# Rescheduling the final expert tiles (transposes, contractions, weighing) and reordering the closing LayerNorm work on ScalarE and VectorE

A Trainium2 kernel in raw Bass, reviewed for correctness before it was run.

## The reference

~~~python
import numpy as np
import jax
import jax.numpy as jnp
def _softmax(x, axis=-1):
    return jax.nn.softmax(x, axis=axis)
def _gelu(x):
    return jax.nn.gelu(x, approximate=True)
def _silu(x):
    return jax.nn.silu(x)
def _sigmoid(x):
    return jax.nn.sigmoid(x)
def _layernorm(x, axis=-1, eps=1e-05):
    m = jnp.mean(x, axis=axis, keepdims=True)
    v = jnp.var(x, axis=axis, keepdims=True)
    return (x - m) / jnp.sqrt(v + eps)
def _scatter_add(tgt, idx, src, axis=0):
    return tgt.at[idx].add(src)
def _segment_sum(src, seg, n):
    return jax.ops.segment_sum(src, seg, n)
kernel_name = 'mk_seq_postln_d1_jaxref_r8_83b021'
def setup_inputs(seed: int=0):
    np.random.seed(seed)
    _w = jnp.asarray
    def _L0_attn_setup():
        import jax, jax.numpy as jnp
        import numpy as np
        B, S, D = (4, 256, 128)
        def _xavier(key, shape):
            bound = float(np.sqrt(6.0 / (shape[0] + shape[1])))
            return jax.random.uniform(key, shape, dtype=jnp.float32, minval=-bound, maxval=bound)
        key = jax.random.key(seed)
        k0, k1, k2, k3 = jax.random.split(key, 4)
        return {'embeddings': jax.random.normal(k0, (B, S, D), dtype=jnp.float32), 'W_Q': _xavier(k1, (D, D)), 'W_K': _xavier(k2, (D, D)), 'W_V': _xavier(k3, (D, D))}
    _L0_attn_in = _L0_attn_setup()
    def _L0_ffn_setup():
        import jax, jax.numpy as jnp
        import numpy as np
        TOP_K = 2
        TEMP = 0.9
        EPS = 1e-05
        B, S, D, F, E = (2, 256, 128, 512, 8)
        def _moe_forward(x, gate_w, gate_b, w1, b1, w2, b2, ln_g, ln_b):
            logits = (x @ gate_w + gate_b) / TEMP
            topk_vals, topk_idx = jax.lax.top_k(logits, TOP_K)
            keep = jax.nn.one_hot(topk_idx, E, dtype=jnp.bool_).any(-2)
            masked = jnp.where(keep, logits, -jnp.inf)
            gate_probs = jax.nn.softmax(masked, axis=-1)
            h = jnp.einsum('bsd,edf->bsef', x, w1) + b1
            h = jax.nn.gelu(h, approximate=False)
            expert_out = jnp.einsum('bsef,efd->bsed', h, w2) + b2
            out = jnp.einsum('bse,bsed->bsd', gate_probs, expert_out)
            mu = out.mean(-1, keepdims=True)
            var = out.var(-1, keepdims=True)
            out = (out - mu) / jnp.sqrt(var + EPS) * ln_g + ln_b
            return out
        key = jax.random.key(seed)
        ks = jax.random.split(key, 4)
        scale_in = 1.0 / np.sqrt(D)
        scale_ff = 1.0 / np.sqrt(F)
        return {'x': jax.random.normal(ks[0], (B, S, D), jnp.float32), 'gate_w': jax.random.normal(ks[1], (D, E), jnp.float32) * scale_in, 'gate_b': jnp.zeros((E,), jnp.float32), 'w1': jax.random.normal(ks[2], (E, D, F), jnp.float32) * scale_in, 'b1': jnp.zeros((E, F), jnp.float32), 'w2': jax.random.normal(ks[3], (E, F, D), jnp.float32) * scale_ff, 'b2': jnp.zeros((E, D), jnp.float32), 'ln_g': jnp.ones((D,), jnp.float32), 'ln_b': jnp.zeros((D,), jnp.float32)}
    _L0_ffn_in = _L0_ffn_setup()
    _d = {'L0_attn_embeddings': _L0_attn_in['embeddings'], 'L0_attn_W_Q': _L0_attn_in['W_Q'], 'L0_attn_W_K': _L0_attn_in['W_K'], 'L0_attn_W_V': _L0_attn_in['W_V'], 'L0_ffn_gate_w': _L0_ffn_in['gate_w'], 'L0_ffn_gate_b': _L0_ffn_in['gate_b'], 'L0_ffn_w1': _L0_ffn_in['w1'], 'L0_ffn_b1': _L0_ffn_in['b1'], 'L0_ffn_w2': _L0_ffn_in['w2'], 'L0_ffn_b2': _L0_ffn_in['b2'], 'L0_ffn_ln_g': _L0_ffn_in['ln_g'], 'L0_ffn_ln_b': _L0_ffn_in['ln_b']}
    _x0 = _d['L0_attn_embeddings']
    _d['L0_attn_embeddings'] = jax.random.normal(jax.random.fold_in(jax.random.key(seed), 1), (8, 512, 128), dtype=_x0.dtype)
    del _x0
    return _d
def reference(L0_attn_embeddings, L0_attn_W_Q, L0_attn_W_K, L0_attn_W_V, L0_ffn_gate_w, L0_ffn_gate_b, L0_ffn_w1, L0_ffn_b1, L0_ffn_w2, L0_ffn_b2, L0_ffn_ln_g, L0_ffn_ln_b):
    def _L0_attn_ref(embeddings, W_Q, W_K, W_V):
        import jax, jax.numpy as jnp
        import numpy as np
        B, S, D = (4, 256, 128)
        def _xavier(key, shape):
            bound = float(np.sqrt(6.0 / (shape[0] + shape[1])))
            return jax.random.uniform(key, shape, dtype=jnp.float32, minval=-bound, maxval=bound)
        _, seq_len, d = embeddings.shape
        Q = embeddings @ W_Q
        K = embeddings @ W_K
        V = embeddings @ W_V
        scale = 1.0 / jnp.sqrt(jnp.float32(d))
        scores = jnp.einsum('bqd,bkd->bqk', Q, K) * scale
        causal = jnp.tril(jnp.ones((seq_len, seq_len), dtype=bool))
        scores = jnp.where(causal[None, :, :], scores, -jnp.inf)
        probs = jax.nn.softmax(scores, axis=-1)
        return jnp.einsum('bqk,bkd->bqd', probs, V)
    def _L0_ffn_ref(x, gate_w, gate_b, w1, b1, w2, b2, ln_g, ln_b):
        import jax, jax.numpy as jnp
        import numpy as np
        TOP_K = 2
        TEMP = 0.9
        EPS = 1e-05
        B, S, D, F, E = (2, 256, 128, 512, 8)
        def _moe_forward(x, gate_w, gate_b, w1, b1, w2, b2, ln_g, ln_b):
            logits = (x @ gate_w + gate_b) / TEMP
            topk_vals, topk_idx = jax.lax.top_k(logits, TOP_K)
            keep = jax.nn.one_hot(topk_idx, E, dtype=jnp.bool_).any(-2)
            masked = jnp.where(keep, logits, -jnp.inf)
            gate_probs = jax.nn.softmax(masked, axis=-1)
            h = jnp.einsum('bsd,edf->bsef', x, w1) + b1
            h = jax.nn.gelu(h, approximate=False)
            expert_out = jnp.einsum('bsef,efd->bsed', h, w2) + b2
            out = jnp.einsum('bse,bsed->bsd', gate_probs, expert_out)
            mu = out.mean(-1, keepdims=True)
            var = out.var(-1, keepdims=True)
            out = (out - mu) / jnp.sqrt(var + EPS) * ln_g + ln_b
            return out
        return _moe_forward(x, gate_w, gate_b, w1, b1, w2, b2, ln_g, ln_b)
    x = L0_attn_embeddings
    x = _layernorm(x + _L0_attn_ref(x, L0_attn_W_Q, L0_attn_W_K, L0_attn_W_V), axis=-1)
    x = _layernorm(x + _L0_ffn_ref(x, L0_ffn_gate_w, L0_ffn_gate_b, L0_ffn_w1, L0_ffn_b1, L0_ffn_w2, L0_ffn_b2, L0_ffn_ln_g, L0_ffn_ln_b), axis=-1)
    return x
_drawn_inputs = setup_inputs
def setup_inputs(seed=0):
    import zlib
    import numpy as np
    out = dict(_drawn_inputs(seed))
    spreads = {'L0_ffn_gate_b': (0.0, 0.1),
     'L0_ffn_b1': (0.0, 0.1),
     'L0_ffn_b2': (0.0, 0.1),
     'L0_ffn_ln_g': (1.0, 0.2),
     'L0_ffn_ln_b': (0.0, 0.1)}
    factors = {}
    for name, (base, spread) in spreads.items():
        noise = np.random.default_rng([zlib.crc32(name.encode()), seed]).standard_normal(out[name].shape)
        drawn = base * np.exp(spread * noise) if base else spread * noise
        out[name] = jnp.asarray(drawn.astype(out[name].dtype))
    for name, factor in factors.items():
        out[name] = (out[name] * factor).astype(out[name].dtype)
    return out
~~~

## The kernel before

This version passed the check below.

Parts that the change does not touch are left out, as marked.

~~~python
from contextlib import ExitStack
import concourse.bass as bass
from concourse import mybir
F32 = mybir.dt.float32
F16 = mybir.dt.float16
BF16 = mybir.dt.bfloat16
I32 = mybir.dt.int32
U32 = mybir.dt.uint32
U8 = mybir.dt.uint8
ALU = mybir.AluOpType
ACT = mybir.ActivationFunctionType
AX = mybir.AxisListType
P = 128
FIRST = 4
UNROLL = 8
LAG = 4
W1_LAG = 3
AHEAD = 3
W1_AHEAD = 2
TEMPERATURE = 0.9
EPS = 1e-5
BSCALE = 64.0
MASKED = -1e30
RSQRT_MAGIC = float(0x5F3759DF)
def moe_block(nc, emb, W_Q, W_K, W_V, gate_w, gate_b, w1, b1, w2, b2, ln_g, ln_b, out):
    B, S, D = emb.shape
    E, _, F = w1.shape
    TB = S // P
    NT = B * TB
    N = NT * P
    FC = F // P
    TOPK = 2
    SCALE = float(D) ** -0.5
    assert D == P and TB == 4 and E == 8
    PARTS = (4, 6, 7, 8)
    NP = len(PARTS)
    REGION = N + P
    SLOTS = REGION * E + (E - 1) * P
    J = N * TOPK // P + E - 1
    FULL = FIRST * TB * TOPK - (E - 1)
    WHOLE = [b * TB * TOPK + E - 1 for b in PARTS]
    REST = J - FULL
    BODIES = -(-J // UNROLL)
    LAST = J - (BODIES - 1) * UNROLL
    BOUND = FULL // UNROLL
    PADS_IN = BOUND - 1
    BLOCKS = 2 * E - 1
    ROW = D + 2
    GATE, BACK = D, D + 1
    slots = nc.dram_tensor("slots", [SLOTS, ROW], F32, kind="Internal").ap()
    returned = nc.dram_tensor("returned", [TOPK * N + BLOCKS * P, D], F32, kind="Internal").ap()
    ctx = ExitStack()
    with ctx:
        def sb(name, shape, dt=F32):
            return ctx.enter_context(nc.sbuf_tensor(name, shape, dt))
        def sem(name):
            return ctx.enter_context(nc.semaphore(name))
# ... lines 58 to 75 left out
        OFF = [P * i * (i + 1) // 2 for i in range(TB + 1)]
# ... lines 77 to 124 left out
        LO = 32
# ... lines 126 to 130 left out
        RING = 4
# ... lines 132 to 137 left out
        Y_RING = 16
        y = x[:, 0:Y_RING, :]
        EARLY = 4 * TB
# ... lines 141 to 145 left out
        bank = [ctx.enter_context(nc.psum_tensor(f"bank{i}", [P, 512], F32)) for i in range(8)]
# ... lines 147 to 150 left out
        def psT(s):
            return ps_of_step[(s - AHEAD) % 4][:, 0:P]
        def psY(s):
            return ps_of_step[(s + LAG) % 4][:, P:P + D]
        prefix_psum = A1[:, P:P + (TB + 1) * E]
        const_ready = sem("const_ready")
# ... lines 157 to 188 left out
        w1_loaded = [sem(f"w1_loaded{s}") for s in range(UNROLL)]
        first_psum, step_done = sem("first_psum"), sem("step_done")
        slotT_ready, h_ready, y_ready = sem("slotT_ready"), sem("h_ready"), sem("y_ready")
        y_returned = [sem(f"y_returned{s}") for s in range(Y_RING)]
        pair_loaded = [sem(f"pair_loaded{b}") for b in range(B)]
        normed, res_ready = sem("normed"), sem("res_ready")
        aggregated, rooted, scaled = sem("aggregated"), sem("rooted"), sem("scaled")
        late_ready = {b: sem(f"late_ready{b}") for b in (4, 5, 6, 7)}
        stored = sem("stored")
        NCONST, FIRST_CONST = 13 + B, 4
        UNITS = 3
        UNIT = [(0, 1), (2,), (3,)]
        block = ctx.enter_context(nc.Block())
        def xn(t):
            return rows[:, 0, t, 0:D]
        def returns_to(end):
            return [16 * len(range(s, end, Y_RING)) for s in range(Y_RING)]
        LOAD_AT = {b: WHOLE[0] + 15 + b for b in range(4)} | {b: WHOLE[1] + 10 + b for b in (4, 5)}
        LN_B_AT = WHOLE[0] - 3
        FINAL_AT, FINAL_SHARE = WHOLE[0] + 7, 6
        NORM_FROM, NORM_AT, OUT_AT, ROOT_AT = 2 * TB, 55, 67, (52, 65)
        LAST_ACT = TB // 2
        ROOTS = ((0, 4), (0, 6), (4, 6), (6, 7), (6, 7), (7, 8), (7, 8))
        def root_tiles(r):
            return slice(ROOTS[r][0] * TB, ROOTS[r][1] * TB)
        @block.sync
        def _(sp):
            emb_t = emb.rearrange("b (t p) d -> b p t d", p=P)
            def load_x(b):
                sp.dma_start(x[:, b * TB:(b + 1) * TB, :], emb_t[b]).then_inc(x_loaded[b], 16)
            def copy_rows(b):
                tiles = slice(b * TB, (b + 1) * TB)
                sp.wait_ge(xn_ready, b + 1)
                sp.dma_start(rows[:, 1, tiles, 0:D], rows[:, 0, tiles, 0:D]).then_inc(rows_copied[b], 16)
            def fill_pads(e, at):
                sp.dma_start(slots[bass.ds(at, P), :], empty[:, e, :]).then_inc(padded_out, 16)
            def pad_rows():
                sp.wait_ge(pads_known, 1)
                _, at = nc.values_load_multi_w_load_instructions(
                    pad_at[0:1, :], engines=[mybir.EngineType.SP], min_val=0, max_val=SLOTS - P,
                    skip_runtime_bounds_check_because="a region has room for a tile behind its last row")
                return at
            def tile_rows(first, n):
                _, at = nc.values_load_multi_w_load_instructions(
                    row_of[0:1, bass.ds(first, n)], engines=[mybir.EngineType.SP], min_val=0, max_val=SLOTS - P,
                    skip_runtime_bounds_check_because="table_link() computes a tile's first row")
                return at
            def tile_experts(first, n):
                _, e = nc.values_load_multi_w_load_instructions(
                    expert_of[0:1, bass.ds(LAG + first, n)], engines=[mybir.EngineType.SP], min_val=0, max_val=E - 1,
                    skip_runtime_bounds_check_because="table_link() computes 0 .. E - 1")
                return e
            def load_w1(j, e):
                sp.wait_ge(step_done, j - UNROLL + 1)
                sp.dma_start(w1_now[:, j % UNROLL, :], w1[bass.ds(e, 1)].rearrange("a p f -> (a p) f")).then_inc(w1_loaded[j % UNROLL], 16)
            def load_slots(s, at):
# ... lines 245 to 278 left out
            for s, at in enumerate(first_rows):
# ... lines 280 to 285 left out
                load_slots(s, at)
            def body(i):
                tiles = LAST if isinstance(i, int) and i == BODIES - 1 else UNROLL
                at = tile_rows(i * UNROLL, tiles)
# ... lines 290 to 293 left out
                for s in range(tiles):
# ... lines 295 to 308 left out
                    for b, at_j in LOAD_AT.items():
                        if isinstance(i, int) and j == at_j:
                            if b in (0, FIRST):
                                wait_whole(0 if b < FIRST else 1)
                            load_pair(b)
            for i in range(1, BOUND):
# ... lines 315 to 324 left out
            out_p = out.rearrange("b (t p) d -> p (b t) d", p=P)
            sp.wait_ge(res_ready, EARLY // 2)
            sp.dma_start(out_p[:, 0:EARLY, :], pair[:, 1, 0:EARLY, :]).then_inc(stored, 16)
            for b, parts in ((4, 1), (5, 1), (6, 1), (7, 2)):
                sp.wait_ge(late_ready[b], parts)
# ... lines 330 to 332 left out
        def _(pe):
# ... lines 334 to 340 left out
            def project_g(b):
                pe.wait_ge(xT_ready, b + 1)
                nc.tensor.matmul(A0[:], mqk[:], xT[:], start=True, stop=True).then_inc(g_psum, 1)
            def project_v(b):
                pe.wait_ge(g_ready, b + 1)
# ... lines 346 to 409 left out
            def transpose_slots(i, s):
                pe.wait_ge(slot_loaded[s], i * 16 + 16)
                if not isinstance(i, int) or i * UNROLL + s - AHEAD >= LAG + 4:
                    pe.wait_ge(y_ready, i * UNROLL + (s - AHEAD - LAG - 3))
                return nc.tensor.transpose(psT(s), slot_x[:, s, 0:D], ident[:])
            def step(b):
# ... lines 416 to 431 left out
                if b == B - 1:
                    pe.wait_ge(v_ready, B)
                    pe.wait_ge(pT_ready, B * UNITS)
                    for s in range(AHEAD):
                        transpose_slots(0, s).then_inc(first_psum, 1)
                if b:
# ... lines 438 to 447 left out
            pe.wait_ge(wT_ready, 1)
            nc.tensor.matmul(A1[:, 2 * P:3 * P], wqkT[:, 0:P], wqkT[:, P:2 * P], start=True, stop=True).then_inc(m_psum, 1)
            pe.wait_ge(m_ready, 1)
            project_g(0)
# ... lines 452 to 462 left out
            def one_hot(e):
                return by_expert[:].bitcast(U8)[:, bass.ds(e[1], 2 * P)].bitcast(F16)
            def expand(i, s, late):
                pe.wait_ge(slotT_ready, i * UNROLL + (s + 1))
                if late:
                    pe.wait_ge(w1_loaded[s], (i - BOUND) * 16 + 16)
                else:
                    pe.wait_ge(w1_ready, i * UNROLL + (s + 1))
                first = isinstance(i, int) and i == 0
                if not first or s > 2:
                    pe.wait_ge(h_ready, i * UNROLL + (s - 2))
                bank_ = psH_first[s] if first else psH[s % 4]
                for c in range(FC):
                    o, cols = bank_[:, c * P:(c + 1) * P], slice(c * P, (c + 1) * P)
                    m = nc.tensor.matmul(o, w1_now[:, s, cols], slot_xT[:, s % RING, :], start=True, stop=True)
                m.then_inc(step_done, 1)
            def contract(j, s, e):
                pe.wait_ge(h_ready, j + 1)
                if not isinstance(j, int) or j > 3:
                    pe.wait_ge(y_ready, j - 3)
                o = psY(s)
                nc.tensor.matmul(o, one_hot(e), bias[:], start=True, stop=False)
                for c in range(FC):
                    w2_c = w2_all[:].bitcast(U8)[:, 4 * c * D:][:, bass.ds(e[0], 4 * D)].bitcast(F32)
                    m = nc.tensor.matmul(o, h[:, s % RING, c * P:(c + 1) * P], w2_c, start=False, stop=(c == FC - 1))
                return m
            def expert_numbers(first, n):
                _, e = nc.values_load_multi_w_load_instructions(expert_of[0:1, bass.ds(first, n)],
                                                                engines=[mybir.EngineType.PE], min_val=0, max_val=E - 1,
                                                                skip_runtime_bounds_check_because="table_link() computes 0 .. E - 1")
                return [(pe.snap(k * (4 * FC * D)), pe.snap(k * (2 * P))) for k in e]
            def body(i, first=False, late=False, last=False):
                tiles = LAST if last else UNROLL
                e = expert_numbers(i * UNROLL, tiles)
                for s in range(tiles):
                    if s + AHEAD < tiles:
                        transpose_slots(i, s + AHEAD)
                    elif not last:
                        transpose_slots(i + 1, s + AHEAD - UNROLL)
                    if not first or s >= LAG:
                        contract(i * UNROLL + s - LAG, (s - LAG) % UNROLL, e[s])
                    if not first and s == 3:
                        pe.wait_ge(route_read, B)
                    expand(i, s, late)
                    if first and s == 0:
                        prefix_sums(B - 2)
                    if first and s == 2:
                        transpose_xn(B - 1)
                    if first and s == 3:
                        gate(B - 1)
                    if first and s == 5:
                        prefix_sums(B - 1)
            body(0, first=True)
            with pe.Fori(1, BOUND) as i:
                body(i)
            pe.wait_ge(numbers_ready, 2)
            with pe.Fori(BOUND, BODIES - 1) as i:
                body(i, late=True)
            body(BODIES - 1, late=True, last=True)
            e = expert_numbers(J, LAG)
            for s in range(LAG):
                contract(J - LAG + s, (J - LAG + s) % UNROLL, e[s]).then_inc(step_done, 1)
        @block.scalar
        def _(act):
            def copy_g(b):
                act.wait_ge(g_psum, b + 1)
                nc.scalar.activation(gT[:], A0[:], ACT.Copy).then_inc(g_ready, 1)
            def copy_v(b):
                act.wait_ge(v_psum, b + 1)
                nc.scalar.activation(v[:].rearrange("p t d -> p (t d)"), A0[:], ACT.Copy).then_inc(v_ready, 1)
            def copy_xnT(b):
                act.wait_ge(xnT_psum, b + 1)
                nc.scalar.activation(xnT[:], A1[:], ACT.Copy).then_inc(xnT_ready, 1)
            def copy_probsT(b, u):
                act.wait_ge(pT_psum, b * UNITS + (u + 1))
                a, n = OFF[UNIT[u][0]], OFF[UNIT[u][-1] + 1] - OFF[UNIT[u][0]]
                nc.scalar.activation(probsT[:, a:a + n], (T0, T1, T0)[u][:, 0:n], ACT.Copy).then_inc(pT_ready, 1)
# ... lines 540 to 555 left out
            def gate_tanh(b):
                tiles = slice(b * TB, (b + 1) * TB)
                act.wait_ge(gap_ready, b + 1)
                nc.scalar.activation(egap[:, tiles], gap[:, tiles], ACT.Tanh, scale=0.5 / TEMPERATURE).then_inc(egap_ready, 1)
            def step(b):
                if b < B - 1:
# ... lines 562 to 589 left out
            for b in range(B):
                step(b)
            def expert_numbers(first, n):
                _, e = nc.values_load_multi_w_load_instructions(expert_of[0:1, bass.ds(first, n)],
                                                                engines=[mybir.EngineType.Activation], min_val=0, max_val=E - 1,
                                                                skip_runtime_bounds_check_because="table_link() computes 0 .. E - 1")
                return e
            def take_w1(s, e):
                nc.scalar.activation(w1_now[:, s % UNROLL, :], w1_all[:, bass.ds(e, 1), :].rearrange("p a f -> p (a f)"),
                                     ACT.Copy).then_inc(w1_ready, 1)
            def gelu(j, s, first):
                act.wait_ge(step_done, j + 1)
                bank_ = psH_first[s] if isinstance(j, int) and j < UNROLL else psH[s % 4]
                for c in range(FC):
                    cols = slice(c * P, (c + 1) * P)
# ... lines 605 to 607 left out
            def scale_and_shift(k):
                return nc.scalar.activation(pair[:, 1, k, :], pair[:, 0, k, :], ACT.Identity,
                                            bias=sum_shift[:, k:k + 1], scale=sum_rstd[:, k:k + 1])
            def normalise(t, done):
                scale_and_shift(t)
                scale_and_shift(t + 1).then_inc(done, 1)
            def take_root(r):
                act.wait_ge(aggregated, r + 1)
                tiles = root_tiles(r)
                nc.scalar.activation(sum_var[:, tiles].rearrange("p (t a) -> p t a", a=1), sum_moments[:, tiles, 1:2],
                                     ACT.Sqrt, bias=eps[:]).then_inc(rooted, 1)
            def normalise_late(b, r, done, n=TB):
# ... lines 620 to 623 left out
            def body(i, first=False, last=False):
                tiles = LAST if last else UNROLL
                late = isinstance(i, int) and i >= BOUND
                n = tiles + W1_AHEAD if not isinstance(i, int) or i < BOUND - 1 else tiles
                e = expert_numbers(i * UNROLL + LAG, n)
                for s in range(tiles):
                    if not late and s + W1_AHEAD < n:
                        take_w1(s + W1_AHEAD, e[s + W1_AHEAD])
                    gelu(i * UNROLL + s, s, act.snap(e[s] * FC))
                    if first and s == 0:
                        normalise_x(B - 1)
                    if first and s == 2:
                        copy_xnT(B - 1)
                    if first and s == 4:
                        gate_tanh(B - 1)
                    if isinstance(i, int):
                        j = i * UNROLL + s
                        if j in ROOT_AT:
                            take_root(ROOT_AT.index(j))
                        if j in (NORM_AT, OUT_AT):
                            act.wait_ge(scaled, 1 if j == NORM_AT else 2)
                        t = NORM_FROM + 2 * (j - NORM_AT)
                        if NORM_FROM <= t < EARLY:
                            normalise(t, normed)
                        if j >= OUT_AT:
                            normalise(2 * (j - OUT_AT), res_ready)
            act.wait_ge(ew_loaded, 16 * 2 * E)
            act.wait_ge(b1_ready, 1)
            act.wait_ge(numbers_ready, 1)
            for s, e in enumerate(expert_numbers(LAG, W1_AHEAD)):
                take_w1(s, e)
            nc.scalar.activation(unused[:], ones[:, 0:1], ACT.Gelu)
            gate_tanh(B - 2)
            body(0, first=True)
            with act.Fori(1, BOUND - 1) as i:
                body(i)
            for i in range(BOUND - 1, BODIES):
                if i == BOUND:
                    act.wait_ge(numbers_ready, 2)
                body(i, last=(i == BODIES - 1))
            take_root(2)
            for t in range(2 * (J - OUT_AT), EARLY, 2):
                normalise(t, res_ready)
            take_root(3)
            normalise_late(4, 2, late_ready[4])
            normalise_late(5, 2, late_ready[5])
            take_root(4)
            take_root(5)
            normalise_late(6, 4, late_ready[6])
            take_root(6)
            normalise_late(7, 6, late_ready[7], LAST_ACT)
        @block.vector
        def _(dve):
            vec = nc.vector
            def maxima(b, u):
                dve.wait_ge(scores_psum, b * UNITS + (u + 1))
                for i in UNIT[u]:
                    m = vec.reduce_max(negmax[:, b * TB + i:b * TB + i + 1], score[i], AX.X, negate=True)
                m.then_inc(negmax_ready, 1)
            def residual(b):
# ... lines 684 to 692 left out
            def rsqrt_step(i, r, variance, tmp):
# ... lines 694 to 699 left out
                elif i == 3:
                    vec.scalar_tensor_tensor(out=tmp, in0=tmp, scalar=-10.0 / 3.0, in1=tmp, op0=ALU.add, op1=ALU.mult)
                elif i == 4:
                    vec.scalar_tensor_tensor(out=r, in0=tmp, scalar=5.0, in1=r, op0=ALU.add, op1=ALU.mult)
                elif i == 6:
                    vec.scalar_tensor_tensor(out=tmp, in0=tmp, scalar=-0.5 * 0.375 ** 3, in1=variance, op0=ALU.mult, op1=ALU.mult)
                else:
                    vec.scalar_tensor_tensor(out=r, in0=tmp, scalar=1.5 * 0.375, in1=r, op0=ALU.add, op1=ALU.mult)
            def add_ln_b(b):
                x1 = rows[:, 0, b * TB:(b + 1) * TB, 0:D]
                vec.tensor_tensor(x1, x1, lnb[:].rearrange("p (a d) -> p a d", a=1).broadcast_to([P, TB, D]), ALU.add)
            def copy_slots(j, s):
                if isinstance(j, int) and j < AHEAD:
                    dve.wait_ge(first_psum, j + 1)
                else:
                    dve.wait_ge(step_done, j - (AHEAD - 1))
                vec.tensor_copy(slot_back[:, bass.ds(j, 1)], slot_x[:, s % UNROLL, BACK:ROW])
                vec.tensor_copy(slot_gate[:, j % (2 * UNROLL):j % (2 * UNROLL) + 1], slot_x[:, s % UNROLL, GATE:BACK]).then_inc(slot_read, 1)
                vec.tensor_copy(slot_xT[:, s % RING, :], psT(s)).then_inc(slotT_ready, 1)
            def norm_and_choose(b, norm=True, choose=True, route=None, table=False):
                c = b - 1
                ctiles, buf = slice(c * TB, (c + 1) * TB), c % 2
                if norm:
                    dve.wait_ge(attn_read, b + 1)
                    for t in range(TB):
                        vec.bn_stats(stats[:, t, :], z[:, t, :])
                if route is not None:
                    route_link(route, 0)
                if choose:
                    dve.wait_ge(logits_psum, b)
                    vec.tensor_tensor(logits[:], A1[:, 0:TB * E].rearrange("p (t e) -> p t e", t=TB),
# ... lines 731 to 734 left out
                if norm:
                    for t in range(TB):
                        vec.bn_aggr(moments[:, t, :], stats[:, t, :])
                if route is not None:
                    route_link(route, 1)
                if choose:
# ... lines 741 to 745 left out
                if norm:
                    vec.tensor_scalar(var[:].rearrange("p (t a) -> p t a", a=1), moments[:, :, 1:2], EPS, None, ALU.add)
                if route is not None:
                    route_link(route, 2)
                if choose:
# ... lines 751 to 759 left out
                if choose:
                    for k in range(TOPK):
                        vec.tensor_tensor(chosen[:, buf, k, :, :],
                                          expert_id[:].rearrange("p (a e) -> p a e", a=1).broadcast_to([P, TB, E]),
                                          topi[:, :, k:k + 1].broadcast_to([P, TB, E]), ALU.is_equal)
                if route is not None:
                    route_link(route, 3)
                if norm:
                    dve.drain()
                    rsqrt_step(1, rstd[:], var[:], square[:])
                if choose:
                    if not norm:
                        dve.drain()
                    vec.tensor_tensor(both[:, buf, 0:TB, :], chosen[:, buf, 0, :, :], chosen[:, buf, 1, :, :], ALU.add).then_inc(both_ready, 1)
# ... lines 774 to 782 left out
            ROUTE_LINKS = 4
            def route_link(b, q):
# ... lines 785 to 802 left out
                else:
                    vec.tensor_copy(slot_of[:, b, :], slot_f[:])
                    vec.tensor_scalar(rows[:, 1, tiles, GATE], egap[:, tiles], 0.5, 0.5, ALU.mult, ALU.add).then_inc(dispatch_ready, 1)
            ONE_EXPERT = 65536.0
            def tiles_by(n, m):
# ... lines 808 to 838 left out
            def rest_table(q):
# ... lines 840 to 868 left out
                elif q == 10:
                    vec.scalar_tensor_tensor(out=found[:], in0=steps[:], scalar=part_at[:, 0:1], in1=tile_start[:],
                                             op0=ALU.add, op1=ALU.add)
                else:
                    split_found(FULL, REST)
            def step(b):
# ... lines 875 to 884 left out
                if b == 1:
                    norm_and_choose(1, norm=False)
                if b == B - 1:
                    for s in range(AHEAD):
                        copy_slots(s, s)
                norm_and_choose(b, choose=b > 1, route=0 if b == 1 else None, table=b - 2 == FIRST - 1)
            def split_biases():
                dve.wait_ge(bias_loaded, 32)
# ... lines 893 to 902 left out
            vec.memset(expert_up[:, :, E - 1:E], -(E - 1) * ONE_EXPERT)
            vec.memset(eps[:], EPS)
            vec.memset(ones[:], 1.0).then_inc(ones_ready, 1)
            dve.wait_ge(ones_ready, 1)
            for u in range(UNITS):
                maxima(0, u)
            dve.wait_ge(const_ready, NCONST)
            split_biases()
            dve.wait_ge(b1_psum, 1)
            vec.tensor_copy(b1_cols[:], A1[:, 0:E * FC]).then_inc(b1_ready, 1)
            step(0)
            dve.wait_ge(gate_loaded, 32)
            for b in range(1, B):
                step(b)
            def weigh(i, s):
                dve.wait_ge(step_done, i * UNROLL + (s + LAG + 1))
                j = i * UNROLL + s
                if j >= Y_RING:
                    dve.wait_ge(y_returned[j % Y_RING], 16 * (j // Y_RING))
                vec.tensor_scalar(y[:, j % Y_RING, :], psY(s), slot_gate[:, j % (2 * UNROLL):j % (2 * UNROLL) + 1], None, ALU.mult).then_inc(y_ready, 1)
            one = "p (t a) -> p t a"
            def over(row, n):
                return row[:].rearrange("p (a d) -> p a d", a=1).broadcast_to([P, n, D])
            def minus_mean_times_rstd(tiles):
                return vec.scalar_tensor_tensor(out=sum_shift[:, tiles].rearrange(one, a=1), in0=sum_moments[:, tiles, 0:1],
                                                scalar=-1.0, in1=sum_rstd[:, tiles].rearrange(one, a=1),
                                                op0=ALU.mult, op1=ALU.mult)
            def add_pair(b):
                tiles = slice(b * TB, (b + 1) * TB)
                dve.wait_ge(pair_loaded[b], 16 * TOPK)
                vec.tensor_tensor(pair[:, 0, tiles, :], pair[:, 0, tiles, :], pair[:, 1, tiles, :], ALU.add)
            def take_stats(b):
                for t in range(b * TB, (b + 1) * TB):
                    vec.bn_stats(sum_stats[:, t, :], pair[:, 0, t, :])
            def aggregate(b):
                for t in range(b * TB, (b + 1) * TB):
                    m = vec.bn_aggr(sum_moments[:, t, :], sum_stats[:, t, :])
                return m
            def times_g(b):
                z_ = pair[:, 1, b * TB:(b + 1) * TB, :]
                vec.tensor_tensor(z_, z_, over(lng, TB), ALU.mult)
            def plus_x(b):
                tiles = slice(b * TB, (b + 1) * TB)
                vec.tensor_tensor(pair[:, 0, tiles, :], pair[:, 1, tiles, :], rows[:, 0, tiles, 0:D], ALU.add)
            def finish_root(r, shifted=True):
                tiles = root_tiles(r)
                dve.wait_ge(rooted, r + 1)
                m = vec.reciprocal(sum_rstd[:, tiles], sum_var[:, tiles])
                if shifted:
                    dve.drain()
                    m = minus_mean_times_rstd(tiles)
                m.then_inc(scaled, 1)
            def centre_times_g(b):
# ... lines 956 to 965 left out
            HEAD = [("add", 3), ("stats", 4), ("aggregate", 2)]
            FUSED = [("centre", 5), ("rescale", 5), ("stats", 4), ("aggregate", 2)]
            PLAIN = [("scale", 3), ("plus", 3), ("stats", 4), ("aggregate", 2)]
            FINAL = [(what, b, cost) for b in range(4) for what, cost in HEAD]
# ... lines 970 to 975 left out
            def finished_by(j):
                share, n = FINAL_SHARE * (j - FINAL_AT), 0
                while n < len(FINAL) and sum(cost for _, _, cost in FINAL[:n + 1]) <= share:
                    n += 1
                return n
            def final_unit(q):
                what, b, _ = FINAL[q]
# ... lines 983 to 988 left out
                elif what == "aggregate":
                    m = aggregate(b)
                    if (b, again) in ((3, False), (5, False), (5, True)):
                        m.then_inc(aggregated, 1)
                elif what == "centre":
# ... lines 994 to 998 left out
                elif what == "plus":
                    plus_x(b)
                else:
                    finish_root(b)
            def take_moments(b):
                dve.drain()
                take_stats(b)
                dve.drain()
                aggregate(b).then_inc(aggregated, 1)
            def last_steps():
                for q in range(finished_by(J), len(FINAL)):
                    final_unit(q)
                add_pair(6)
                take_moments(6)
                finish_root(2)
                centre_times_g(6)
                finish_root(3)
                dve.drain()
                times_rstd_plus_x(6)
                take_moments(6)
                add_pair(7)
                take_moments(7)
                finish_root(4)
                centre_times_g(7)
                finish_root(5)
                dve.drain()
                times_rstd_plus_x(7)
                take_moments(7)
                finish_root(6)
                dve.drain()
                for t in range(7 * TB + LAST_ACT, 8 * TB):
                    m = vec.tensor_scalar(pair[:, 1, t, :], pair[:, 0, t, :], sum_rstd[:, t:t + 1], sum_shift[:, t:t + 1],
                                          ALU.mult, ALU.add)
                m.then_inc(late_ready[7], 1)
            def body(i, first=False, last=False):
                for s in range(LAST if last else UNROLL):
                    if not last or s + AHEAD < LAST:
                        copy_slots(i * UNROLL + s + AHEAD, s + AHEAD)
                    if s >= LAG:
                        weigh(i, s - LAG)
                    elif not first:
                        weigh(i - 1, s - LAG + UNROLL)
                    if first and s == 3:
                        norm_and_choose(B, norm=False)
                    if first and s in (6, 7):
                        for q in (2 * s - 12, 2 * s - 11):
                            dve.drain()
                            route_link(B - 1, q)
                    if isinstance(i, int) and i == 1:
                        for q in ((0, 1, 2, 3), (4, 5), (6, 7), (8,), (9,), (10, 11), (), ())[s]:
                            dve.drain()
                            rest_table(q)
                    j = i * UNROLL + s
                    if j == LN_B_AT:
                        dve.wait_ge(small_loaded, 32)
                        dve.wait_ge(dispatched[0], 16 * TOPK * FIRST * TB)
                        dve.wait_ge(dispatched[1], 16 * TOPK * (B - FIRST) * TB)
                    if LN_B_AT <= j < LN_B_AT + B:
                        add_ln_b(j - LN_B_AT)
                    if j >= FINAL_AT:
                        for q in range(finished_by(j), finished_by(j + 1)):
                            final_unit(q)
            for q in range(ROUTE_LINKS):
                dve.drain()
                route_link(B - 2, q)
            body(0, first=True)
            for i in range(1, BODIES):
                body(i, last=(i == BODIES - 1))
            for j in range(J - LAG, J):
                weigh(j // UNROLL, j % UNROLL)
            last_steps()
        @block.gpsimd
        def _(pool):
            made = sem("made")
            g_ = nc.gpsimd
            g_.memset(ident[:], 0.0).then_inc(made, 1)
            g_.memset(mask[:], 0.0).then_inc(made, 1)
            pool.wait_ge(made, 2)
            g_.affine_select(out=ident[:], in_=ident[:], compare_op=ALU.not_equal, fill=1.0, base=0,
                             pattern=[[-1, P]], channel_multiplier=1).then_inc(const_ready, 1)
            g_.affine_select(out=mask[:], in_=mask[:], compare_op=ALU.is_ge, fill=MASKED, base=0,
                             pattern=[[-1, P]], channel_multiplier=1).then_inc(const_ready, 1)
            g_.memset(before[:], 1.0).then_inc(const_ready, 1)
            pool.wait_ge(const_ready, 3)
# ... lines 1083 to 1085 left out
            g_.memset(ones_h[:], 1.0).then_inc(const_ready, 1)
            small = dict(channel_multiplier=0, allow_small_or_imprecise_dtypes=True)
            g_.iota(expert_id[:], [[1, E]], base=0, **small).then_inc(const_ready, 1)
            g_.iota(tile_start[:], [[P, REST]], base=0, **small).then_inc(const_ready, 1)
            g_.iota(first_place[:], [[REGION, E]], base=0, **small).then_inc(const_ready, 1)
            for b in range(B):
                g_.iota(rows[:, :, b * TB:(b + 1) * TB, BACK], [[N, TOPK], [1, TB]], base=b * S, channel_multiplier=TB,
                        allow_small_or_imprecise_dtypes=True).then_inc(const_ready, 1)
            g_.memset(expert_of[:], 0).then_inc(const_ready, 1)
            g_.memset(bias[:], 0.0).then_inc(const_ready, 1)
# ... lines 1096 to 1098 left out
            g_.iota(empty[:, :, BACK], [[P, BLOCKS]], base=TOPK * N, channel_multiplier=1,
                    allow_small_or_imprecise_dtypes=True).then_inc(const_ready, 1)
            hot = by_expert[:].rearrange("p (e m) -> p e m", e=E)
            g_.affine_select(out=hot, in_=hot, compare_op=ALU.not_equal, fill=1.0 / BSCALE, base=0,
# ... lines 1103 to 1106 left out
            RETURNS_AHEAD = 3
            def dispatch(b, t):
                for k in range(TOPK):
                    c = k * TB + t
                    g_.indirect_dma_start(slots, bass.IndirectOffsetOnAxis(ap=slot_of[:, b, c:c + 1], axis=0),
                                          rows[:, k, b * TB + t, :], None).then_inc(dispatched[0 if b < FIRST else 1], 16)
            def give_back(j):
                pool.wait_ge(y_ready, j + 1)
# ... lines 1115 to 1126 left out
_INS = ["L0_attn_embeddings", "L0_attn_W_Q", "L0_attn_W_K", "L0_attn_W_V", "L0_ffn_gate_w", "L0_ffn_gate_b",
        "L0_ffn_w1", "L0_ffn_b1", "L0_ffn_w2", "L0_ffn_b2", "L0_ffn_ln_g", "L0_ffn_ln_b"]
def kernel(**inputs):
# ... lines 1130 to 1135 left out
    for name in _INS:
        a = _np.ascontiguousarray(inputs[name])
        arrays[f"in_{name}_dram"] = a
        args.append(nc.dram_tensor(f"in_{name}_dram", a.shape, _mybir.dt.from_np(a.dtype), kind="ExternalInput").ap())
    shape = arrays["in_L0_attn_embeddings_dram"].shape
    args.append(nc.dram_tensor("out_0_dram", shape, _mybir.dt.float32, kind="ExternalOutput").ap())
# ... lines 1142 to 1145 left out
~~~

## The change

The change shortens the tail of the expert pipeline. `LAST_STEP` and `contracted_in()` pull the last contractions closer to their expansions, and the last two slot transposes share one step, so only two contractions remain after the last expansion. Two output normalisations per side of the roots are moved off the critical ScalarE path. For the last two batch rows, root 4 is finished before pair 7 is added, and root 5 skips the shift that nobody reads.

~~~diff
--- before.py
+++ after.py
@@ -210,8 +210,12 @@
         LAST_ACT = TB // 2
         ROOTS = ((0, 4), (0, 6), (4, 6), (6, 7), (6, 7), (7, 8), (7, 8))
         def root_tiles(r):
             return slice(ROOTS[r][0] * TB, ROOTS[r][1] * TB)
+        LAST_STEP = {J - 8: J - 5, J - 7: J - 4, J - 6: J - 3, J - 5: J - 3, J - 4: J - 2, J - 3: J - 1, J - 2: J, J - 1: J + 1}
+        assert LAST == 7 and LAG == 4
+        def contracted_in(j):
+            return LAST_STEP.get(j, j + LAG)
         @block.sync
         def _(sp):
             emb_t = emb.rearrange("b (t p) d -> b p t d", p=P)
             def load_x(b):
@@ -490,15 +494,15 @@
                 _, e = nc.values_load_multi_w_load_instructions(expert_of[0:1, bass.ds(first, n)],
                                                                 engines=[mybir.EngineType.PE], min_val=0, max_val=E - 1,
                                                                 skip_runtime_bounds_check_because="table_link() computes 0 .. E - 1")
                 return [(pe.snap(k * (4 * FC * D)), pe.snap(k * (2 * P))) for k in e]
-            def body(i, first=False, late=False, last=False):
-                tiles = LAST if last else UNROLL
+            def body(i, first=False, late=False):
+                tiles = UNROLL
                 e = expert_numbers(i * UNROLL, tiles)
                 for s in range(tiles):
                     if s + AHEAD < tiles:
                         transpose_slots(i, s + AHEAD)
-                    elif not last:
+                    else:
                         transpose_slots(i + 1, s + AHEAD - UNROLL)
                     if not first or s >= LAG:
                         contract(i * UNROLL + s - LAG, (s - LAG) % UNROLL, e[s])
                     if not first and s == 3:
@@ -511,18 +515,29 @@
                     if first and s == 3:
                         gate(B - 1)
                     if first and s == 5:
                         prefix_sums(B - 1)
+            def last_body():
+                i, first = BODIES - 1, (BODIES - 1) * UNROLL
+                e = expert_numbers(first, LAST)
+                for s in range(LAST):
+                    for t in {0: (3,), 1: (4,), 2: (5, 6)}.get(s, ()):
+                        transpose_slots(i, t)
+                    if s == 5:
+                        e += expert_numbers(J, LAG)
+                    for j in range(first - LAG, J):
+                        if contracted_in(j) == first + s:
+                            contract(j, j % UNROLL, e[j - first + LAG])
+                    expand(i, s, True)
+                for j in (J - 2, J - 1):
+                    contract(j, j % UNROLL, e[j - first + LAG]).then_inc(step_done, 1)
             body(0, first=True)
             with pe.Fori(1, BOUND) as i:
                 body(i)
             pe.wait_ge(numbers_ready, 2)
             with pe.Fori(BOUND, BODIES - 1) as i:
                 body(i, late=True)
-            body(BODIES - 1, late=True, last=True)
-            e = expert_numbers(J, LAG)
-            for s in range(LAG):
-                contract(J - LAG + s, (J - LAG + s) % UNROLL, e[s]).then_inc(step_done, 1)
+            last_body()
         @block.scalar
         def _(act):
             def copy_g(b):
                 act.wait_ge(g_psum, b + 1)
@@ -644,9 +659,9 @@
                             act.wait_ge(scaled, 1 if j == NORM_AT else 2)
                         t = NORM_FROM + 2 * (j - NORM_AT)
                         if NORM_FROM <= t < EARLY:
                             normalise(t, normed)
-                        if j >= OUT_AT:
+                        if OUT_AT <= j < J - 2:
                             normalise(2 * (j - OUT_AT), res_ready)
             act.wait_ge(ew_loaded, 16 * 2 * E)
             act.wait_ge(b1_ready, 1)
             act.wait_ge(numbers_ready, 1)
@@ -661,11 +676,13 @@
                 if i == BOUND:
                     act.wait_ge(numbers_ready, 2)
                 body(i, last=(i == BODIES - 1))
             take_root(2)
-            for t in range(2 * (J - OUT_AT), EARLY, 2):
+            for t in range(2 * (J - 2 - OUT_AT), 3 * TB, 2):
                 normalise(t, res_ready)
             take_root(3)
+            for t in range(3 * TB, EARLY, 2):
+                normalise(t, res_ready)
             normalise_late(4, 2, late_ready[4])
             normalise_late(5, 2, late_ready[5])
             take_root(4)
             take_root(5)
@@ -711,9 +728,9 @@
             def copy_slots(j, s):
                 if isinstance(j, int) and j < AHEAD:
                     dve.wait_ge(first_psum, j + 1)
                 else:
-                    dve.wait_ge(step_done, j - (AHEAD - 1))
+                    dve.wait_ge(step_done, min(j, J - 2) - (AHEAD - 1))
                 vec.tensor_copy(slot_back[:, bass.ds(j, 1)], slot_x[:, s % UNROLL, BACK:ROW])
                 vec.tensor_copy(slot_gate[:, j % (2 * UNROLL):j % (2 * UNROLL) + 1], slot_x[:, s % UNROLL, GATE:BACK]).then_inc(slot_read, 1)
                 vec.tensor_copy(slot_xT[:, s % RING, :], psT(s)).then_inc(slotT_ready, 1)
             def norm_and_choose(b, norm=True, choose=True, route=None, table=False):
@@ -914,10 +931,10 @@
             dve.wait_ge(gate_loaded, 32)
             for b in range(1, B):
                 step(b)
             def weigh(i, s):
-                dve.wait_ge(step_done, i * UNROLL + (s + LAG + 1))
                 j = i * UNROLL + s
+                dve.wait_ge(step_done, contracted_in(j) + 1)
                 if j >= Y_RING:
                     dve.wait_ge(y_returned[j % Y_RING], 16 * (j // Y_RING))
                 vec.tensor_scalar(y[:, j % Y_RING, :], psY(s), slot_gate[:, j % (2 * UNROLL):j % (2 * UNROLL) + 1], None, ALU.mult).then_inc(y_ready, 1)
             one = "p (t a) -> p t a"
@@ -1015,13 +1032,13 @@
                 finish_root(3)
                 dve.drain()
                 times_rstd_plus_x(6)
                 take_moments(6)
+                finish_root(4)
                 add_pair(7)
                 take_moments(7)
-                finish_root(4)
                 centre_times_g(7)
-                finish_root(5)
+                finish_root(5, shifted=False)
                 dve.drain()
                 times_rstd_plus_x(7)
                 take_moments(7)
                 finish_root(6)
@@ -1031,14 +1048,20 @@
                                           ALU.mult, ALU.add)
                 m.then_inc(late_ready[7], 1)
             def body(i, first=False, last=False):
                 for s in range(LAST if last else UNROLL):
-                    if not last or s + AHEAD < LAST:
+                    if not last:
                         copy_slots(i * UNROLL + s + AHEAD, s + AHEAD)
-                    if s >= LAG:
-                        weigh(i, s - LAG)
-                    elif not first:
-                        weigh(i - 1, s - LAG + UNROLL)
+                        if s >= LAG:
+                            weigh(i, s - LAG)
+                        elif not first:
+                            weigh(i - 1, s - LAG + UNROLL)
+                    else:
+                        for t in {0: (3,), 1: (4,), 2: (5, 6)}.get(s, ()):
+                            copy_slots(i * UNROLL + t, t)
+                        for k in range(i * UNROLL - LAG, J):
+                            if contracted_in(k) == i * UNROLL + s:
+                                weigh(k // UNROLL, k % UNROLL)
                     if first and s == 3:
                         norm_and_choose(B, norm=False)
                     if first and s in (6, 7):
                         for q in (2 * s - 12, 2 * s - 11):
@@ -1063,9 +1086,9 @@
                 route_link(B - 2, q)
             body(0, first=True)
             for i in range(1, BODIES):
                 body(i, last=(i == BODIES - 1))
-            for j in range(J - LAG, J):
+            for j in (J - 2, J - 1):
                 weigh(j // UNROLL, j % UNROLL)
             last_steps()
         @block.gpsimd
         def _(pool):
~~~

## The check

The check is the build for the chip, then a run in the instruction-level simulator with its race detector on. The run must end, and the outputs must be finite and agree with the reference within bounds. The ways it can end:

A. it passes
B. a data race: two accesses to the same memory (SBUF, PSUM or DRAM) that nothing orders, a PSUM bank conflict among them
C. a semaphore race: a wait that different increments can meet, or an increment or clear that is not ordered with a wait and can change what the wait sees
D. deadlock or hang: instructions wait on each other for ever, whether the build finds the cycle, the simulator stops, or the run times out
E. NaN or inf turns up in an output or on the way
F. wrong values: finite, but they differ from the reference by more than the check allows
G. a read of memory that was never written or still holds another tile's data, or an access out of bounds
H. the build refuses the kernel: no space, an operand or instruction that the hardware rules do not allow, or a check of the builder such as low-precision accumulation
I. the chip stops the program with an error

## The review, before the run

Numbers: J = 71, BODIES = 9, LAST = 7, BOUND = 3. `LAST_STEP` maps 63→66, 64→67, 65→68, 66→68, 67→69, 68→70, 69→71, 70→72. Tiles 60, 61 and 62 keep steps 64, 65 and 66.

**step_done.** Expansions bring it to 71, and the two trailing contractions bring it to 72 and 73. `weigh` waits for `contracted_in(j) + 1`, which is 72 and 73 for tiles 69 and 70. In earlier steps the contraction precedes the counting expansion in PE order. Safe.

**ps_of_step banks.**
- Step 66 transposes 69 and 70 into banks 2 and 3, then contracts 62 and 63 into the same banks. The transposes wait for y_ready 59 and 60, so tiles 58 and 59 have been read.
- VectorE copies both slots at step_done ≥ 67, through `min(j, J - 2)`.
- Contractions 66 and 67 reuse banks 2 and 3 after y_ready 63 and 64. VectorE reaches those counts only after copying 69 and 70.
- Contractions 64, 65, 68, 69 and 70 are covered in the same way by `y_ready >= j - 3`. Safe.

**slot_xT, ring of 4.** Tile 70 overwrites tile 66's place. Its wait of 67 means expansion 66 is complete. It is exact but sufficient.

**h, ring of 4.** No contraction is later than before, so gelu(j), which waits for step_done j + 1, still follows contraction j − 4.

**Expert registers.** `e[j - first + LAG]` is e[j − 60]. The four added values arrive at s = 5, the first step that needs e[7]. Safe.

**Deadlock.** Contraction 68 in step 70 needs gelu(68), which follows ScalarE's wait for scaled ≥ 2 at j = 67. The unit costs put root 1 near VectorE step 65 to 67, well before step 70. `finish_root(4)` needs rooted 5. ScalarE gets there after aggregated 5 and scaled 3, both already given. No cycle found.

**res_ready.** Two normalisations in the body, then t = 4, 6, 8, 10, then 12 and 14, give eight increments. SP waits for 8. Scaled still counts to 7 with `shifted=False`.

**VectorE tail, least trust.** The old order was `take_moments(7)`, `finish_root(4)`, `centre_times_g(7)`. `finish_root(4)` contains `dve.drain()` between its reciprocal and `minus_mean_times_rstd`. That drain also finished the four `bn_aggr` writes to `sum_moments[:, 28:32, :]` before centring used those means.

The new order puts `finish_root(4)` ahead of `add_pair(7)`. `take_moments(7)` ends with `aggregate(b).then_inc(aggregated, 1)`, and `centre_times_g(7)` follows immediately. Its name, and its place ahead of the root, say that it subtracts the mean in `sum_moments`. No VectorE wait and no drain lies between them. The wait inside `finish_root(5, shifted=False)` comes only afterwards.

Batch 6 still has `finish_root(2)` and its drain in that gap. The Trainium skill's "VectorE: DVE Perf Modes" page says program order on VectorE does not make a read after a write safe, and names a per-partition scalar operand as a case read stale.

Three instructions separate each tile's `bn_aggr` from its reader. `take_moments` nevertheless drains between four `bn_stats` and four `bn_aggr` at the same distance, so the kernel does not rely on spacing. The body of `centre_times_g` is not shown. The visible helpers of its kind (`add_pair`, `take_stats`, `times_g`, `plus_x`) hold no drain, and callers such as `last_steps` supply it. A drain inside `centre_times_g` would clear this.

Other tail reads are covered. `times_rstd_plus_x(7)` has an explicit drain, `finish_root(6)` drains inside, and root 6 rewrites the shift that root 5 now skips. Shapes, dtypes and numerics are otherwise unchanged.

Chances: A 0.21, B 0.68, C 0.02, D 0.04, E 0.01, F 0.02, G 0.01, H 0.01, I 0.00.

Forecast: B.

## The result

The version failed with a data race.

~~~text
RaceCondition: Single-core race (core 0)
READ(sum_moments) without proper synchronization with prior op WRITE(sum_moments) which is DVE instruction #895, but this READ is only synchronized with DVE instructions through #894.
Prior Instruction I-7089 : DVE BNStatsAggregate out=[dt.float32@sum_moments_set+56:[[64, 128], [1, 2]]] in=[dt.float32@sum_stats_set+168:[[192, 128], [1, 6]]] 
Current Instruction I-7093 : DVE TensorScalarPtr out=[dt.float32@pair_set+7680:[[8192, 128], [1, 128]]] in=[dt.float32@pair_set+3584:[[8192, 128], [1, 128]], dt.float32@sum_moments_set+56:[[64, 128], [1, 1]], dt.float32@lng_set:[[128, 128], [1, 128]]] op0=AluOpType.subtract reverse0=False op1=AluOpType.mult reverse1=False apply_transpose=False is_tensor_scalar_addr=False is_scalar_tensor_tensor=True is_tensor_tensor_scan=False negate_second_output=False 
~~~

## The repair

A later version passed the same check. Against the failing version:

~~~diff
--- before.py
+++ after.py
@@ -1030,18 +1030,19 @@
                 finish_root(2)
                 centre_times_g(6)
                 finish_root(3)
                 dve.drain()
                 times_rstd_plus_x(6)
                 take_moments(6)
                 finish_root(4)
                 add_pair(7)
                 take_moments(7)
+                dve.drain()
                 centre_times_g(7)
                 finish_root(5, shifted=False)
                 dve.drain()
                 times_rstd_plus_x(7)
                 take_moments(7)
                 finish_root(6)
                 dve.drain()
                 for t in range(7 * TB + LAST_ACT, 8 * TB):
                     m = vec.tensor_scalar(pair[:, 1, t, :], pair[:, 0, t, :], sum_rstd[:, t:t + 1], sum_shift[:, t:t + 1],
~~~

## Why

**The fault.** The change moved `finish_root(4)` in `last_steps()` from behind `take_moments(7)` to in front of `add_pair(7)`. That left these two calls next to each other:

`take_moments(7)`
`centre_times_g(7)`

`take_moments` ends with `aggregate(b).then_inc(aggregated, 1)`, four `bn_aggr` writes to `sum_moments`. The centring step then reads those means. Nothing on VectorE orders the read after the writes.

**What ordered them before.** In the passing version `finish_root(4)` stood in that gap. With its default `shifted=True` it runs `reciprocal`, then `dve.drain()`, then `minus_mean_times_rstd(tiles)`. That drain, which reads as part of root 4's own arithmetic, also closed the moments of batch 7.

Its wait `dve.wait_ge(rooted, r + 1)` did not. Root 4 is taken after `aggregated` reaches 5. Counting the increments: three come from the final units, numbers 4 and 5 from the two `take_moments(6)` calls, and number 6 from the first `take_moments(7)`. A `rooted` of 5 therefore says nothing of batch 7.

**The message, decoded.**
- The write goes to `sum_moments_set+56` and reads `sum_stats_set+168`. With two moments and six statistics per tile, 56 / 2 = 28 and 168 / 6 = 28. Tile 28 is 7·TB, the first tile of batch 7.
- The read is a `TensorScalarPtr` with `op0=AluOpType.subtract` and `op1=AluOpType.mult`. It takes `pair_set+3584` (28·128), the scalar at `sum_moments_set+56`, and `lng_set`, and it writes `pair_set+7680` (4096 + 28·128, so `pair[:, 1, 28, :]`). That is the first centring instruction of batch 7.
- The write is VectorE instruction #895 and the read is covered only through #894. The last ordering point thus lies just before the first `bn_aggr`, which fits the `dve.drain()` between `take_stats(b)` and `aggregate(b)`. Whether #894 is that drain or the instruction before it is not settled.
- I-7089 and I-7093 leave room for three instructions, which fits the `bn_aggr` of tiles 29 to 31. The checker does not accept that distance as ordering.

**The repair.** It is one line, `dve.drain()` between `take_moments(7)` and `centre_times_g(7)`. It restores the ordering point that moved away with `finish_root(4)`, and it covers all four tiles, not only the one reported. It is a cure: VectorE finishes the four aggregate writes before the first centring read starts.

**What is not at fault.** The other edits are unchanged in the repaired version, which passed: `LAST_STEP`, `contracted_in`, `last_body`, the doubled `copy_slots`, the `normalise` split. `finish_root(5, shifted=False)` also drops an internal drain, but it runs after the centring step and an explicit `dve.drain()` follows it. Batch 6 kept `finish_root(2)`, with its drain, between `take_moments(6)` and `centre_times_g(6)`.

**Not settled.** The report names only tile 28. Tiles 29 to 31 being exposed in the same way follows from the code order. Putting `finish_root(4)` back in its old place would also restore the drain, but this is not run with the rest of the change.

## On a chip

Harm on a chip is possible but not shown. The Trainium skill's "VectorE: DVE Perf Modes" page reports a fresh statistic read stale as the very next operation's per-partition scalar, but also that one intervening VectorE operation removed the effect, and here three `bn_aggr` appear to lie between the reported writer and reader. A stale mean would give wrong values without any error; the code guarantees only what a drain or semaphore orders.

## The review in hindsight

The review was right in letter and in place. The deciding step was asking what the moved call had been doing for its neighbours: "That drain also finished the four `bn_aggr` writes to `sum_moments[:, 28:32, :]` before centring used those means." It then checked that no wait or drain remained in the gap and compared batch 6, where `finish_root(2)` still supplies one.

It also dealt correctly with the tempting excuse of distance. It counted three instructions between writer and reader, then noted that `take_moments` drains at the same spacing. The tool's instruction numbers fit that count.

The one open point, a possible drain inside the unprinted body of `centre_times_g`, was stated as such, as what would clear the finding. The tool message closes it. No real flaw appears: the counts for `step_done`, `y_ready`, `res_ready` and the banks agree with the repaired version passing unchanged in those places.

## What to carry to other kernels

When a helper call is moved, list the drains and waits inside it and ask which neighbouring reads relied on them, not only what the helper itself reads and writes. On VectorE, program order and a few instructions of distance did not satisfy the race checker for a write followed by a read of the same bytes; a drain did. When a semaphore wait seems to cover such a pair, count its increments: here the wait on `rooted` in `finish_root(4)` reached only back to the previous batch.
